# Reworked tail of the last Q-pass group: partial results added into PSUM between products, a separate DVE epilogue, and a finer final store

A Trainium2 kernel in raw Bass, reviewed for correctness before it was run.

## The reference

~~~python
import numpy as np
import jax
import jax.numpy as jnp
def _softmax(x, axis=-1):
    return jax.nn.softmax(x, axis=axis)
def _gelu(x):
    return jax.nn.gelu(x, approximate=True)
def _silu(x):
    return jax.nn.silu(x)
def _sigmoid(x):
    return jax.nn.sigmoid(x)
def _layernorm(x, axis=-1, eps=1e-05):
    m = jnp.mean(x, axis=axis, keepdims=True)
    v = jnp.var(x, axis=axis, keepdims=True)
    return (x - m) / jnp.sqrt(v + eps)
def _scatter_add(tgt, idx, src, axis=0):
    return tgt.at[idx].add(src)
def _segment_sum(src, seg, n):
    return jax.ops.segment_sum(src, seg, n)
kernel_name = 'mk_rec_standalone_d1_rec_r8_78d53a'
def setup_inputs(seed: int=0):
    np.random.seed(seed)
    _w = jnp.asarray
    def _rec_inputs():
        import jax
        import jax.numpy as jnp
        _rk = jax.random.key(seed)
        r_x = -0.000520686 + 1.00062 * jax.random.normal(jax.random.fold_in(_rk, 1), (2048, 512), jnp.float32)
        return r_x
    r_x = _rec_inputs()
    def _L0_rec_setup():
        import jax, jax.numpy as jnp
        import numpy as np
        B, N, H, L = (512, 512, 1024, 8)
        key = jax.random.key(seed)
        k1, k2, k3, k4 = jax.random.split(key, 4)
        x = jax.random.normal(k1, (B, N), dtype=jnp.float32)
        beta = jax.random.uniform(k2, (H, L, N), dtype=jnp.float32)
        bound = 1.0 / np.sqrt(N)
        W = jax.random.uniform(k3, (H, N), minval=-bound, maxval=bound, dtype=jnp.float32)
        b = jax.random.uniform(k4, (H,), minval=-bound, maxval=bound, dtype=jnp.float32)
        return {'x': x, 'beta': beta, 'W': W, 'b': b}
    _L0_rec_all = _L0_rec_setup()
    _L0_rec_in = {k: v for k, v in _L0_rec_all.items() if k in ('beta', 'W', 'b')}
    del _L0_rec_all
    return {'r_x': r_x, 'L0_rec_beta': _L0_rec_in['beta'], 'L0_rec_W': _L0_rec_in['W'], 'L0_rec_b': _L0_rec_in['b']}
def reference(r_x, L0_rec_beta, L0_rec_W, L0_rec_b):
    import jax
    import jax.numpy as jnp
    def _L0_rec_ref(x, beta, W, b):
        import jax, jax.numpy as jnp
        import numpy as np
        B, N, H, L = (512, 512, 1024, 8)
        s = jnp.einsum('bn,hln->bhl', x, beta)
        ssq = jnp.einsum('bn,hln->bhl', x * x, beta * beta)
        fm = 0.5 * jnp.sum(s * s - ssq, axis=-1)
        linear_out = x @ W.T + b
        return fm + linear_out
    y = _L0_rec_ref(r_x, L0_rec_beta, L0_rec_W, L0_rec_b)
    return y
_drawn_inputs = setup_inputs
def setup_inputs(seed=0):
    import zlib
    import numpy as np
    out = dict(_drawn_inputs(seed))
    spreads = {}
    factors = {'L0_rec_W': 64.0, 'L0_rec_b': 64.0}
    for name, (base, spread) in spreads.items():
        noise = np.random.default_rng([zlib.crc32(name.encode()), seed]).standard_normal(out[name].shape)
        drawn = base * np.exp(spread * noise) if base else spread * noise
        out[name] = jnp.asarray(drawn.astype(out[name].dtype))
    for name, factor in factors.items():
        out[name] = (out[name] * factor).astype(out[name].dtype)
    return out
~~~

## The kernel before

This version passed the check below.

Parts that the change does not touch are left out, as marked.

~~~python
from contextlib import ExitStack
import concourse.bass as bass
from concourse import mybir
P = 128
B, N, H, L = 2048, 512, 1024, 8
COLS = 512
PAIRS = B // (2 * P)
HALF = PAIRS // 2
CHUNKS = H * L // (2 * COLS)
CHUNK_H = H // CHUNKS
KP = 2
OPS = 7
WARM_UP = 10
A11, A12, A22, S4, S1, S2, S3 = range(OPS)
A21 = S4
T1, B22, B11, B21, T2, T3, T4 = range(OPS)
B12 = T1
SQUARED = [B12, B11, B22, B21]
W_PASS, Q_PASS = 0, CHUNKS + 1
FIRST_MAIN, FIRST_Q = PAIRS, PAIRS * Q_PASS
GROUPS = PAIRS * (Q_PASS + 1)
DIRECT = 2
SPLIT_ORDER = [T3, B11, T1, B22, T2, B21, T4]
SUM_ORDER = [T3, T1, T2, T4]
FIRST_SPLITS = 9
PREPARED = [2, 3, 4, 5, 6, 7, PAIRS + 6, PAIRS + 7] + list(range(FIRST_Q, GROUPS))
SUMMED_IN = {g: g - 1 if g > FIRST_Q + 1 else g - 2 for g in PREPARED}
SUMMED_IN.update({PAIRS + 6: PAIRS + 3, FIRST_Q: FIRST_Q - 3, FIRST_Q + 1: FIRST_Q - 2})
SQUARED_IN = {g: g - 2 if g > FIRST_Q + 1 else SUMMED_IN[g] for g in PREPARED if g >= FIRST_Q}
SPLIT_IN = {g: g - 1 for g in PREPARED}
SPLIT_IN.update({PAIRS + 6: PAIRS + 4, FIRST_Q: FIRST_Q - 2, FIRST_Q + 1: FIRST_Q - 1})
def order_of(n):
# ... lines 33 to 36 left out
    return list(range(HALF, PAIRS)) + list(range(HALF))
def pair_of(g):
    return order_of(g // PAIRS)[g % PAIRS]
def slot_of(g):
# ... lines 41 to 65 left out
def fm_layer(nc, x_p, beta_p, w_p, bias, out):
# ... lines 67 to 69 left out
    ALU = mybir.AluOpType
    ACT = mybir.ActivationFunctionType
    AX_X = mybir.AxisListType.X
    s_hi_kept = nc.dram_tensor("s_hi_kept", [PAIRS, P, OPS * 256], f32, kind="Internal").ap()
    s_lo_kept = nc.dram_tensor("s_lo_kept", [PAIRS, P, OPS * 256], f32, kind="Internal").ap()
    q_kept = nc.dram_tensor("q_kept", [P, 2, 2, KP, COLS], f32, kind="Internal").ap()
    acc_kept = nc.dram_tensor("acc_kept", [B, H], f32, kind="Internal").ap()
    with ExitStack() as ctx:
        def sb(name, shape, dt=f32):
            return ctx.enter_context(nc.sbuf_tensor(name, shape, dt))
        def sem(name):
            return ctx.enter_context(nc.semaphore(name))
        with ExitStack() as early:
            def early_sb(name, shape):
                return early.enter_context(nc.sbuf_tensor(name, shape, f32))
# ... lines 85 to 102 left out
        banks = [ctx.enter_context(nc.psum_tensor(f"bank{i}", [P, COLS], f32)) for i in range(8)]
# ... lines 104 to 120 left out
        acc_stored = [sem(f"acc_stored{i}") for i in range(2)]
        f_loaded = [sem(f"f_loaded{i}") for i in range(PAIRS)]
        bias_loaded = sem("bias_loaded")
        stored = sem("stored")
        x_squared = sem("x_squared")
        s_summed = sem("s_summed")
# ... lines 127 to 137 left out
        p1_made = sem("p1_made")
        p2_made = sem("p2_made")
        p3_made = sem("p3_made")
        p4_made = sem("p4_made")
        p5_made = sem("p5_made")
        p6_made = sem("p6_made")
        p7_made = sem("p7_made")
        r1_copied = sem("r1_copied")
        r5_copied = sem("r5_copied")
        r7_copied = sem("r7_copied")
        r2_added = sem("r2_added")
        r57_added = sem("r57_added")
        c11_taken = sem("c11_taken")
        c12_added = sem("c12_added")
        c21_added = sem("c21_added")
        c22_added = sem("c22_added")
        squared = sem("squared")
        rows_summed = sem("rows_summed")
        acc_biased = sem("acc_biased")
        acc_added = sem("acc_added")
        p5_taken = sem("p5_taken")
        p7_taken = sem("p7_taken")
        f22_added = sem("f22_added")
        o11_added = sem("o11_added")
        f12_added = sem("f12_added")
        f21_added = sem("f21_added")
        o22_added = sem("o22_added")
        block = ctx.enter_context(nc.Block())
        def as_f32(ap):
            return ap.bitcast(f32)
        def bank(g, product):
            return banks[4 * (g % 2) + product][:, :]
        BANK_A, BANK_B, BANK_E, BANK_D = range(4)
        def x_at(g):
            return s_lo_in[:, slot_of(g), :, :]
        def t_at(n, op):
            return t_hi_in[:, 1, op, :, :] if n == 0 else t_lo_in[:, n % 2, op, :, :]
        def f_at(i):
            if i < 6:
                part = (t_lo_in if i < 3 else t_hi_in)[:, 0, :, :, :].rearrange("p o k c -> p (o k c)")
                return part[:, i % 3 * 2 * H:(i % 3 + 1) * 2 * H].rearrange("p (r h) -> p r h", r=2)
            return cs[:, i % 2, :, :, :].rearrange("p r c h -> p r (c h)")
        def wait_cs_free(engine, g):
            if g < FIRST_MAIN + 2:
                engine.wait_ge(v_stored[g % 2], 32 * (g // 2))
            else:
                engine.wait_ge(rows_summed, g - FIRST_MAIN - 1)
        def squares_at(g):
            return cs[:, g % 2, :, :, :].rearrange("p r c h -> p (r c h)")
        @block.sync
        def _(sp):
# ... lines 189 to 194 left out
            def load_x(g):
                blocks = x_at(g)[:, 0:4, :].rearrange("p b c -> p (b c)")
                sp.dma_start(blocks, x_p[pair_of(g)]).then_inc(x_loaded[slot_of(g)], 16)
            def load_x_part(pair, blocks, loaded):
                sp.dma_start(s_lo_in[:, pair, blocks, :].rearrange("p b c -> p (b c)"),
                             x_p[pair][:, 256 * blocks.start:256 * blocks.stop]).then_inc(loaded, 16)
            def store_s(g):
                sp.wait_ge(s_hi_ready, s_split_place(g))
                sp.wait_ge(s_lo_ready, s_split_place(g))
                slot = slot_of(g)
                sp.dma_start(s_hi_kept[pair_of(g)], as_f32(s_hi[:, slot, :, :].rearrange("p o c -> p (o c)"))
                             ).then_inc(s_stored[slot], 16)
                sp.dma_start(s_lo_kept[pair_of(g)], as_f32(s_lo[:, slot, :, :].rearrange("p o c -> p (o c)"))
                             ).then_inc(s_stored[slot], 16)
            def load_s(g):
                slot = slot_of(g)
                sp.dma_start(as_f32(s_hi[:, slot, :, :].rearrange("p o c -> p (o c)")), s_hi_kept[pair_of(g)]
                             ).then_inc(s_loaded[slot], 16)
                sp.dma_start(as_f32(s_lo[:, slot, :, :].rearrange("p o c -> p (o c)")), s_lo_kept[pair_of(g)]
                             ).then_inc(s_loaded[slot], 16)
            def store_q(n):
# ... lines 216 to 219 left out
            def store_v(g):
                rows = 2 * pair_of(g) * P
                if g < DIRECT:
                    sp.wait_ge(direct_copied, 6 + 2 * g)
                else:
                    sp.wait_ge(c21_added, count(g))
                    sp.wait_ge(c22_added, count(g))
                sp.dma_start(acc_kept[rows + P:rows + 2 * P, :],
                             cs[:, g % 2, 1, :, :].rearrange("p c h -> p (c h)")).then_inc(v_stored[g % 2], 16)
                if g >= DIRECT:
                    sp.wait_ge(c11_taken, count(g))
                    sp.wait_ge(c12_added, count(g))
                sp.dma_start(acc_kept[rows:rows + P, :], cs[:, g % 2, 0, :, :].rearrange("p c h -> p (c h)")
                             ).then_inc(v_stored[g % 2], 16)
            def acc_part(g):
                n, p = g // PAIRS, pair_of(g)
                return acc_kept.rearrange("(t p) h -> p t h", p=P)[:, 2 * p:2 * p + 2,
                                                                   (n - 1) * CHUNK_H:n * CHUNK_H]
            def load_acc(g):
                m = g - FIRST_MAIN
                if g // PAIRS == 1:
                    sp.wait_ge(v_stored[pair_of(g) % 2], 32 * (pair_of(g) // 2 + 1))
                if m >= 2:
                    sp.wait_ge(acc_stored[g % 2], 16 * (m // 2))
                sp.dma_start(acc[:, g % 2, :, :], acc_part(g)).then_inc(acc_loaded[g % 2], 16)
            def store_acc(g):
                sp.wait_ge(acc_added, g - FIRST_MAIN + 1)
                sp.dma_start(acc_part(g), acc[:, g % 2, :, :]).then_inc(acc_stored[g % 2], 16)
            def load_f(i):
                last = FIRST_Q - PAIRS + i
                sp.wait_ge(acc_stored[last % 2], 16 * ((last - FIRST_MAIN) // 2 + 1))
                if i >= 6:
                    sp.wait_ge(rows_summed, FIRST_Q - FIRST_MAIN - 1 + i % 2)
                sp.dma_start(f_at(i), acc_kept.rearrange("(t p) h -> p t h", p=P)[:, 2 * i:2 * i + 2, :]
                             ).then_inc(f_loaded[i], 16)
            def store_rows(g):
                i, rows = g - FIRST_Q, 2 * pair_of(g) * P
                f = f_at(i)
                sp.wait_ge(c12_added, count(g))
                sp.dma_start(out[rows:rows + P, COLS:], f[:, 0, COLS:]).then_inc(stored, 16)
                sp.wait_ge(c21_added, count(g))
                sp.wait_ge(o22_added, i + 1)
                sp.dma_start(out[rows + P:rows + 2 * P, :], f[:, 1, :]).then_inc(stored, 16)
                sp.wait_ge(o11_added, i + 1)
                sp.dma_start(out[rows:rows + P, 0:COLS], f[:, 0, 0:COLS]).then_inc(stored, 16)
            load_x_part(0, slice(0, 2), x0_front_loaded)
            load_first(B11, b11_loaded)
            load_x_part(0, slice(2, 4), x0_rest_loaded)
            load_x_part(1, slice(0, 4), x1_loaded)
            load_first(B21, b21_loaded)
            load_first(B12, b12_loaded)
            load_first(B22, b22_loaded)
            load_x(2)
            load_x(3)
            load_blocks(1)
            sp.dma_start(bias_all[:, :], bias.to_broadcast([P, H])).then_inc(bias_loaded, 16)
            sp.wait_ge(direct_made, 6)
# ... lines 277 to 283 left out
            for g in range(DIRECT, FIRST_MAIN):
# ... lines 285 to 288 left out
                if g + HALF < FIRST_MAIN:
                    sp.wait_ge(p2_made, count(g))
                    sp.wait_ge(s_stored[slot_of(g)], 32)
                    load_x(g + HALF)
            for g in range(FIRST_MAIN, FIRST_Q):
                n, i = g // PAIRS, g % PAIRS
                if n > 1 or i > 0:
                    load_acc(g)
                if i == 0:
                    sp.wait_ge(p2_made, count(g - 1))
                    if n + 1 == Q_PASS:
                        store_q(n)
# ... lines 301 to 303 left out
                if to in PREPARED:
                    sp.wait_ge(p2_made, count(g - 1))
                    if n == 1:
                        sp.wait_ge(s_stored[slot_of(to)], 32)
# ... lines 308 to 315 left out
                if 1 <= i <= HALF and to not in PREPARED:
                    sp.wait_ge(p2_made, count(g - 1))
                    if n == 1 or (n == 2 and slot_of(to) < 2):
                        sp.wait_ge(s_stored[slot_of(to)], 64)
                    load_s(to)
                if n == 1 and i >= 6:
                    store_s(g)
            for g in range(FIRST_Q, GROUPS):
                i = g - FIRST_Q
                if i <= HALF:
                    sp.wait_ge(p2_made, count(g - 1))
                    load_x(g + HALF - 1)
                if i == 0:
                    load_f(0)
                    load_f(1)
                    store_acc(FIRST_Q - 1)
                    for other in range(2, 6):
                        load_f(other)
                if 1 <= i <= 2:
                    load_f(5 + i)
                if i:
                    store_rows(g - 1)
            store_rows(GROUPS - 1)
            sp.wait_ge(stored, 48 * PAIRS)
        @block.tensor
        def _(pe):
            pe.wait_ge(warm_up_ready, 1)
            for _ in range(WARM_UP):
                nc.tensor.matmul(banks[-1][:, :], warm_up[:, 0:P], warm_up, start=True, stop=True)
            def product(to, slot, s_op, hi, lo, k, start, stop, t_ready=None):
                cols = slice(k * P, (k + 1) * P)
                if t_ready:
                    pe.wait_ge(t_hi_ready, t_ready)
                nc.tensor.matmul(to, s_hi[:, slot, s_op, cols], hi[:, k, :],
                                 start=start, stop=False, skip_group_check=True)
                if t_ready:
                    pe.wait_ge(t_lo_ready, t_ready)
                nc.tensor.matmul(to, s_hi[:, slot, s_op, cols], lo[:, k, :],
                                 start=False, stop=False, skip_group_check=True)
                return nc.tensor.matmul(to, s_lo[:, slot, s_op, cols], hi[:, k, :],
                                        start=False, stop=stop, skip_group_check=True)
            def whole(g, place, s_op, t_op, start):
                n = g // PAIRS
                for k in range(KP):
                    ready = t_split_place(n, t_op, k) if g % PAIRS == 0 or g <= DIRECT else None
                    made = product(bank(g, place), slot_of(g), s_op, t_hi[:, n % 2, t_op, :, :],
                                   t_lo[:, n % 2, t_op, :, :], k, start and k == 0, k == KP - 1, ready)
                return made
            def first_product(g, place, s_op, x_split):
                hi, lo = t_hi[:, 0, B11, :, :], t_lo[:, 0, B11, :, :]
                pe.wait_ge(s_hi_ready, x_split)
                for k in range(KP):
                    cols = slice(k * P, (k + 1) * P)
                    pe.wait_ge(t_hi_ready, t_split_place(0, B11, k))
                    nc.tensor.matmul(bank(g, place), s_hi[:, g, s_op, cols], hi[:, k, :],
                                     start=k == 0, stop=False, skip_group_check=True)
                    pe.wait_ge(t_lo_ready, t_split_place(0, B11, k))
                    nc.tensor.matmul(bank(g, place), s_hi[:, g, s_op, cols], lo[:, k, :],
                                     start=False, stop=False, skip_group_check=True)
                pe.wait_ge(s_lo_ready, x_split)
                for k in range(KP):
                    nc.tensor.matmul(bank(g, place), s_lo[:, g, s_op, k * P:(k + 1) * P], hi[:, k, :],
                                     start=False, stop=k == KP - 1, skip_group_check=True)
            first_product(0, BANK_A, A11, 1)
            first_product(0, BANK_D, A21, 2)
            first_product(1, BANK_A, A11, 3)
            first_product(1, BANK_D, A21, 3)
            for g in range(DIRECT):
                whole(g, BANK_A, A12, B21, False).then_inc(direct_made, 1)
                whole(g, BANK_D, A22, B21, False).then_inc(direct_made, 1)
            for g in range(DIRECT):
                for place, s_op in ((BANK_E, A11), (BANK_B, A21)):
                    for k in range(KP):
                        product(bank(g, place), g, s_op, t_lo[:, 1, T2, :, :], t_lo[:, 1, T3, :, :], k,
                                k == 0, k == KP - 1, B12_SPLIT_PLACE)
            for g in range(DIRECT):
                whole(g, BANK_E, A12, B22, False).then_inc(direct_made, 1)
                whole(g, BANK_B, A22, B22, False).then_inc(direct_made, 1)
            def wait_bank(g, place):
                before = g - 2
                if before < DIRECT:
                    pe.wait_ge(direct_copied, {BANK_A: 1, BANK_D: 2, BANK_E: 5, BANK_B: 6}[place] + 2 * before)
                elif place == BANK_A and before >= FIRST_Q:
                    pe.wait_ge(o11_added, before - FIRST_Q + 1)
                else:
                    pe.wait_ge({BANK_A: c11_taken, BANK_B: r2_added, BANK_E: c12_added,
                                BANK_D: c21_added}[place], count(before))
            for g in range(DIRECT, GROUPS):
                n, i = g // PAIRS, g % PAIRS
                if g in PREPARED:
                    pe.wait_ge(s_lo_ready, s_split_place(g))
                elif i >= HALF:
                    pe.wait_ge(s_loaded[slot_of(g)], 32 * (n if slot_of(g) >= 2 else n - 1))
                wait_bank(g, BANK_E)
                whole(g, BANK_E, S1, T1, True).then_inc(p5_made, 1)
                wait_bank(g, BANK_D)
                whole(g, BANK_D, S3, T3, True).then_inc(p7_made, 1)
                wait_bank(g, BANK_A)
                whole(g, BANK_A, A11, B11, True).then_inc(p1_made, 1)
                wait_bank(g, BANK_B)
                whole(g, BANK_B, S2, T2, True).then_inc(p6_made, 1)
                if g <= FIRST_Q:
                    pe.wait_ge(r5_copied, count(g))
                else:
                    pe.wait_ge(p5_taken, g - FIRST_Q)
                whole(g, BANK_E, S4, B22, False).then_inc(p3_made, 1)
                if g <= FIRST_Q:
                    pe.wait_ge(r7_copied, count(g))
                else:
                    pe.wait_ge(p7_taken, g - FIRST_Q)
                whole(g, BANK_D, A22, T4, False).then_inc(p4_made, 1)
                pe.wait_ge(r1_copied, count(g))
                whole(g, BANK_A, A12, B21, False).then_inc(p2_made, 1)
        @block.scalar
        def _(act):
            def split_high(n, op, ks=slice(0, KP)):
                nc.scalar.copy(t_hi[:, n % 2, op, ks, :], t_at(n, op)[:, ks, :]).then_inc(t_hi_ready, 1)
            def square_beta(n, j):
                made = 4 * (n - 1) + j
                if made:
                    act.wait_ge(q_summed, made)
                nc.scalar.activation(ub[:, :, :], t_at(n, SQUARED[j]), ACT.Square).then_inc(beta_squared, 1)
            def wait_summed(n, op):
                act.wait_ge(first_t_summed if n == 1 else t_summed, t_sum_place(n, op))
            def step(n, s):
                if s == 1:
                    act.wait_ge(right_loaded, 16 * n)
                    if n < Q_PASS:
                        square_beta(n, 0)
                    if n == 1:
                        act.wait_ge(t_lo_ready, FIRST_SPLITS)
                    wait_summed(n, T3)
                    split_high(n, T3)
                elif s == 2:
# ... lines 450 to 473 left out
            def split_s(g):
                act.wait_ge(s_summed, s_sum_place(g))
                nc.scalar.copy(s_hi[:, slot_of(g), :, :], x_at(g)).then_inc(s_hi_ready, 1)
            def split_x(pair, blocks):
                nc.scalar.copy(s_hi[:, pair, blocks, :], s_lo_in[:, pair, blocks, :]).then_inc(s_hi_ready, 1)
            def square_x(g):
                act.wait_ge(x_loaded[slot_of(g)], x_loads(g))
                nc.scalar.activation(x_at(g)[:, 0:4, :], x_at(g)[:, 0:4, :], ACT.Square).then_inc(x_squared, 1)
            def copy_direct(number):
# ... lines 483 to 485 left out
                act.wait_ge(direct_made, number + 1)
                nc.scalar.copy(cs[:, g, row, half, :], bank(g, place)).then_inc(direct_copied, 1)
            def copy_r1(g):
                act.wait_ge(p1_made, count(g))
                if g > DIRECT:
                    act.wait_ge(r2_added, count(g - 1))
                nc.scalar.copy(r1[:, :], bank(g, BANK_A)).then_inc(r1_copied, 1)
            def copy_r5(g):
                act.wait_ge(p5_made, count(g))
                if g > DIRECT:
                    act.wait_ge(c22_added, count(g - 1))
                nc.scalar.copy(r5[:, :], bank(g, BANK_E)).then_inc(r5_copied, 1)
            def copy_r7(g):
                act.wait_ge(p7_made, count(g))
                if g > DIRECT:
                    act.wait_ge(r57_added, count(g - 1))
                nc.scalar.copy(r7[:, :], bank(g, BANK_D)).then_inc(r7_copied, 1)
            def take_c11(g):
                act.wait_ge(p2_made, count(g))
                wait_cs_free(act, g)
                if g < FIRST_MAIN:
                    nc.scalar.copy(cs[:, g % 2, 0, 0, :], bank(g, BANK_A)).then_inc(c11_taken, 1)
                else:
                    nc.scalar.activation(cs[:, g % 2, 0, 0, :], bank(g, BANK_A), ACT.Square
                                         ).then_inc(c11_taken, 1)
            def square_rest(g):
                act.wait_ge(c12_added, count(g))
                act.wait_ge(c21_added, count(g))
                act.wait_ge(c22_added, count(g))
                nc.scalar.activation(squares_at(g)[:, COLS:], squares_at(g)[:, COLS:], ACT.Square
# ... lines 516 to 527 left out
            act.wait_ge(b12_loaded, 16)
            nc.scalar.copy(t_lo[:, 1, T2, :, :], t_at(0, B12)).then_inc(t_hi_ready, 1)
            act.wait_ge(b22_loaded, 16)
            split_high(0, B22)
# ... lines 532 to 548 left out
            for g in range(DIRECT, FIRST_Q):
                if g > DIRECT:
                    take_c11(g - 1)
                copy_r5(g)
                if g > FIRST_MAIN:
                    square_rest(g - 1)
                copy_r7(g)
                copy_r1(g)
                for other in groups_for(SQUARED_IN, g):
                    square_x(other)
                for s in steps_in(g):
                    step(g // PAIRS + 1, s)
                for other in groups_for(SUMMED_IN, g):
                    split_s(other)
            take_c11(FIRST_Q - 1)
            copy_r5(FIRST_Q)
            square_rest(FIRST_Q - 1)
            copy_r7(FIRST_Q)
            for g in range(FIRST_Q, GROUPS):
                for other in groups_for(SUMMED_IN, g):
                    split_s(other)
                copy_r1(g)
                for other in groups_for(SQUARED_IN, g):
                    square_x(other)
        @block.vector
        def _(dve):
            nc.vector.memset(warm_up, 0.0).then_inc(warm_up_ready, 1)
            def split_low(n, op, ks=slice(0, KP)):
                dve.wait_ge(t_hi_ready, t_split_place(n, op, ks.stop - 1))
                nc.vector.tensor_tensor(t_lo[:, n % 2, op, ks, :], t_at(n, op)[:, ks, :],
                                        as_f32(t_hi[:, n % 2, op, ks, :]), ALU.subtract
                                        ).then_inc(t_lo_ready, 1)
            def sum_squares(n, j):
                dve.wait_ge(beta_squared, 4 * (n - 1) + j + 1)
                if j == 0 and n > 1:
                    dve.wait_ge(q_stored, 16 * (n - 1))
                right, low = SQUARED[j] in (B12, B22), SQUARED[j] in (B21, B22)
                half = COLS // L
                nc.vector.tensor_reduce(
                    q_part[:, int(low), :, int(right) * half:(int(right) + 1) * half],
                    ub[:, :, :].rearrange("p k (h l) -> p k h l", l=L), AX_X, ALU.add).then_inc(q_summed, 1)
            def sum_t(n, op, left, right):
                nc.vector.tensor_tensor(t_at(n, op), t_at(n, left), t_at(n, right), ALU.subtract
                                        ).then_inc(first_t_summed, 1)
            def sum_step(s):
                if s == 1:
# ... lines 595 to 636 left out
            def sum_s(g):
# ... lines 638 to 641 left out
                else:
                    dve.wait_ge(x_squared, g - FIRST_Q + 1)
                nc.vector.tensor_tensor(at[:, S1, :], at[:, A21, :], at[:, A22, :], ALU.add).then_inc(s_summed, 1)
                nc.vector.tensor_tensor(at[:, S3, :], at[:, A11, :], at[:, A21, :], ALU.subtract
                                        ).then_inc(s_summed, 1)
# ... lines 647 to 656 left out
            def split_x(pair, blocks, made):
                dve.wait_ge(s_hi_ready, made)
                nc.vector.tensor_tensor(s_lo[:, pair, blocks, :], s_lo_in[:, pair, blocks, :],
                                        as_f32(s_hi[:, pair, blocks, :]), ALU.subtract).then_inc(s_lo_ready, 1)
            def add_r2(g):
                dve.wait_ge(p6_made, count(g))
                dve.wait_ge(r1_copied, count(g))
                if g > FIRST_Q:
                    dve.wait_ge(o22_added, g - FIRST_Q)
                elif g > DIRECT:
                    dve.wait_ge(c21_added, count(g - 1))
                    dve.wait_ge(c22_added, count(g - 1))
                nc.vector.tensor_tensor(r2[:, :], bank(g, BANK_B), r1[:, :], ALU.add).then_inc(r2_added, 1)
            def add_c12(g):
                dve.wait_ge(p3_made, count(g))
                dve.wait_ge(r2_added, count(g))
                wait_cs_free(dve, g)
                nc.vector.tensor_tensor(cs[:, g % 2, 0, 1, :], bank(g, BANK_E), r2[:, :], ALU.add
                                        ).then_inc(c12_added, 1)
            def add_c21(g):
                dve.wait_ge(p4_made, count(g))
                wait_cs_free(dve, g)
                nc.vector.tensor_tensor(cs[:, g % 2, 1, 0, :], bank(g, BANK_D), r2[:, :], ALU.add
                                        ).then_inc(c21_added, 1)
            def sum_rows(g):
                m = g - FIRST_MAIN
# ... lines 683 to 691 left out
                nc.vector.scalar_tensor_tensor(acc[:, g % 2, :, :], sums[:, :, :], 0.5, acc[:, g % 2, :, :],
                                               ALU.mult, ALU.add).then_inc(acc_added, 1)
            def add_o11(g):
                i = g - FIRST_Q
                f = f_at(i)
                dve.wait_ge(p2_made, count(g))
                dve.wait_ge(f_loaded[i], 16)
                nc.vector.tensor_tensor(f[:, 0, 0:COLS], bank(g, BANK_A), f[:, 0, 0:COLS], ALU.add
                                        ).then_inc(o11_added, 1)
            split_x(0, slice(0, 2), 1)
            for k in range(KP):
# ... lines 703 to 725 left out
            for g in range(DIRECT, FIRST_MAIN):
# ... lines 727 to 729 left out
                for other in groups_for(SPLIT_IN, g):
                    split_s(other)
                for other in groups_for(SUMMED_IN, g):
                    sum_s(other)
                add_r2(g)
                for s in steps_in(g):
                    sum_step(s)
                add_c12(g)
                add_c21(g)
            for g in range(FIRST_MAIN, FIRST_Q):
                for s in steps_in(g - 1):
                    step((g - 1) // PAIRS + 1, s)
                for other in groups_for(SPLIT_IN, g):
                    split_s(other)
                if g > FIRST_MAIN:
                    sum_rows(g - 1)
                add_r2(g)
                add_c12(g)
                for other in groups_for(SUMMED_IN, g):
                    sum_s(other)
                add_c21(g)
            for g in range(FIRST_Q, GROUPS):
                i = g - FIRST_Q
                f = f_at(i)
                for other in groups_for(SUMMED_IN, g):
                    sum_s(other)
                if i:
                    dve.wait_ge(f_loaded[i], 16)
                    dve.wait_ge(p5_made, count(g))
                    nc.vector.tensor_tensor(f[:, 1, COLS:], bank(g, BANK_E), f[:, 1, COLS:], ALU.add
                                            ).then_inc(p5_taken, 1)
                    dve.wait_ge(p7_made, count(g))
                    dve.wait_ge(p5_taken, i)
                    nc.vector.tensor_tensor(f[:, 1, COLS:], bank(g, BANK_D), f[:, 1, COLS:], ALU.add
                                            ).then_inc(p7_taken, 1)
                    for other in groups_for(SPLIT_IN, g):
                        split_s(other)
                else:
                    sum_rows(g - 1)
                add_r2(g)
                if i:
                    add_o11(g - 1)
                if g == GROUPS - 1:
                    dve.wait_ge(r2_added, count(g))
                    nc.vector.tensor_tensor(f[:, 0, COLS:], f[:, 0, COLS:], r2[:, :], ALU.add).then_inc(f12_added, 1)
                    nc.vector.tensor_tensor(f[:, 1, 0:COLS], f[:, 1, 0:COLS], r2[:, :], ALU.add
                                            ).then_inc(f21_added, 1)
                dve.wait_ge(p3_made, count(g))
                dve.wait_ge(f12_added, i + 1)
                nc.vector.tensor_tensor(f[:, 0, COLS:], bank(g, BANK_E), f[:, 0, COLS:], ALU.add
                                        ).then_inc(c12_added, 1)
                dve.wait_ge(p4_made, count(g))
                dve.wait_ge(f21_added, i + 1)
                nc.vector.tensor_tensor(f[:, 1, 0:COLS], bank(g, BANK_D), f[:, 1, 0:COLS], ALU.add
                                        ).then_inc(c21_added, 1)
            add_o11(GROUPS - 1)
        @block.gpsimd
        def _(pool):
            def sum_t(n, op, left, right):
                nc.gpsimd.tensor_tensor(t_at(n, op), t_at(n, left), t_at(n, right), ALU.subtract
                                        ).then_inc(t_summed, 1)
            def step(n, s):
                if s == 1:
                    pool.wait_ge(right_loaded, 16 * n)
                    sum_t(n, T3, B22, B12)
                elif s == 2:
                    pool.wait_ge(left_loaded, 16 * n)
                    pool.wait_ge(t_summed, t_sum_place(n, T3))
                    if n < Q_PASS:
                        pool.wait_ge(beta_squared, 4 * (n - 1) + 1)
                    sum_t(n, T1, B12, B11)
                elif s == 3:
                    pool.wait_ge(t_summed, t_sum_place(n, T1))
                    sum_t(n, T2, B22, T1)
                elif s == 5:
                    pool.wait_ge(t_summed, t_sum_place(n, T2))
                    sum_t(n, T4, B21, T2)
            for g in range(DIRECT, FIRST_Q):
                n = g // PAIRS
                if n:
                    for s in steps_in(g):
                        step(n + 1, s)
                pool.wait_ge(r5_copied, count(g))
                pool.wait_ge(r7_copied, count(g))
                nc.gpsimd.tensor_tensor(r5[:, :], r5[:, :], r7[:, :], ALU.add).then_inc(r57_added, 1)
                pool.wait_ge(r57_added, count(g))
                pool.wait_ge(r2_added, count(g))
                wait_cs_free(pool, g)
                nc.gpsimd.tensor_tensor(cs[:, g % 2, 1, 1, :], r5[:, :], r2[:, :], ALU.add).then_inc(c22_added, 1)
                if g >= FIRST_MAIN:
                    m = g - FIRST_MAIN
# ... lines 821 to 823 left out
                    part = bias_all[:, None, (n - 1) * CHUNK_H:n * CHUNK_H].to_broadcast([P, 2, CHUNK_H])
                    nc.gpsimd.tensor_tensor(acc[:, g % 2, :, :], acc[:, g % 2, :, :], part, ALU.add
                                            ).then_inc(acc_biased, 1)
            for g in range(FIRST_Q, GROUPS):
                i = g - FIRST_Q
                f = f_at(i)
                if i == 0:
                    pool.wait_ge(r5_copied, count(g))
                    pool.wait_ge(r7_copied, count(g))
                    nc.gpsimd.tensor_tensor(r5[:, :], r5[:, :], r7[:, :], ALU.add).then_inc(r57_added, 1)
                pool.wait_ge(f_loaded[i], 16)
                pool.wait_ge(r2_added, count(g))
                if g < GROUPS - 1:
                    nc.gpsimd.tensor_tensor(f[:, 0, COLS:], f[:, 0, COLS:], r2[:, :], ALU.add).then_inc(f12_added, 1)
                    nc.gpsimd.tensor_tensor(f[:, 1, 0:COLS], f[:, 1, 0:COLS], r2[:, :], ALU.add
                                            ).then_inc(f21_added, 1)
                if i:
                    pool.wait_ge(p7_taken, i)
                else:
                    pool.wait_ge(r57_added, count(g))
                    nc.gpsimd.tensor_tensor(f[:, 1, COLS:], f[:, 1, COLS:], r5[:, :], ALU.add).then_inc(f22_added, 1)
                    pool.wait_ge(f22_added, 1)
                nc.gpsimd.tensor_tensor(f[:, 1, COLS:], f[:, 1, COLS:], r2[:, :], ALU.add).then_inc(o22_added, 1)
def kernel(r_x, L0_rec_beta, L0_rec_W, L0_rec_b):
    import numpy as np
# ... lines 849 to 862 left out
    args = [nc.dram_tensor(name, a.shape, mybir.dt.from_np(a.dtype), kind="ExternalInput").ap()
            for name, a in arrays.items()]
    out = nc.dram_tensor("out", (B, H), mybir.dt.float32, kind="ExternalOutput").ap()
# ... lines 866 to 869 left out
~~~

## The change

The change shortens the tail after the last group's matmuls. VectorE adds the stored `f` blocks into banks E, D and A between each bank's first and second product, so TensorE accumulates the remaining product onto them and each block needs only one add of `r2`, or a plain copy, afterwards. The last C11 block leaves PSUM in two halves, one through VectorE and one through ScalarE. The last rows are stored in four DMAs, each issued when its block is ready.

~~~diff
--- before.py
+++ after.py
@@ -161,8 +161,12 @@
         o11_added = sem("o11_added")
         f12_added = sem("f12_added")
         f21_added = sem("f21_added")
         o22_added = sem("o22_added")
+        e_raised = sem("e_raised")
+        d_raised = sem("d_raised")
+        a_raised = sem("a_raised")
+        o11_copied = sem("o11_copied")
         block = ctx.enter_context(nc.Block())
         def as_f32(ap):
             return ap.bitcast(f32)
         def bank(g, product):
@@ -251,8 +255,20 @@
                 if i >= 6:
                     sp.wait_ge(rows_summed, FIRST_Q - FIRST_MAIN - 1 + i % 2)
                 sp.dma_start(f_at(i), acc_kept.rearrange("(t p) h -> p t h", p=P)[:, 2 * i:2 * i + 2, :]
                              ).then_inc(f_loaded[i], 16)
+            def store_last_rows():
+                i, rows = PAIRS - 1, 2 * pair_of(GROUPS - 1) * P
+                f = f_at(i)
+                sp.wait_ge(o22_added, i + 1)
+                sp.dma_start(out[rows + P:rows + 2 * P, COLS:], f[:, 1, COLS:]).then_inc(stored, 16)
+                sp.wait_ge(c12_added, count(GROUPS - 1))
+                sp.dma_start(out[rows:rows + P, COLS:], f[:, 0, COLS:]).then_inc(stored, 16)
+                sp.wait_ge(c21_added, count(GROUPS - 1))
+                sp.dma_start(out[rows + P:rows + 2 * P, 0:COLS], f[:, 1, 0:COLS]).then_inc(stored, 16)
+                sp.wait_ge(o11_added, i + 1)
+                sp.wait_ge(o11_copied, 1)
+                sp.dma_start(out[rows:rows + P, 0:COLS], f[:, 0, 0:COLS]).then_inc(stored, 16)
             def store_rows(g):
                 i, rows = g - FIRST_Q, 2 * pair_of(g) * P
                 f = f_at(i)
                 sp.wait_ge(c12_added, count(g))
@@ -334,10 +350,10 @@
                 if 1 <= i <= 2:
                     load_f(5 + i)
                 if i:
                     store_rows(g - 1)
-            store_rows(GROUPS - 1)
-            sp.wait_ge(stored, 48 * PAIRS)
+            store_last_rows()
+            sp.wait_ge(stored, 48 * PAIRS + 16)
         @block.tensor
         def _(pe):
             pe.wait_ge(warm_up_ready, 1)
             for _ in range(WARM_UP):
@@ -417,15 +433,21 @@
                 if g <= FIRST_Q:
                     pe.wait_ge(r5_copied, count(g))
                 else:
                     pe.wait_ge(p5_taken, g - FIRST_Q)
+                if g == GROUPS - 1:
+                    pe.wait_ge(e_raised, 1)
                 whole(g, BANK_E, S4, B22, False).then_inc(p3_made, 1)
                 if g <= FIRST_Q:
                     pe.wait_ge(r7_copied, count(g))
                 else:
                     pe.wait_ge(p7_taken, g - FIRST_Q)
+                if g == GROUPS - 1:
+                    pe.wait_ge(d_raised, 1)
                 whole(g, BANK_D, A22, T4, False).then_inc(p4_made, 1)
                 pe.wait_ge(r1_copied, count(g))
+                if g == GROUPS - 1:
+                    pe.wait_ge(a_raised, 1)
                 whole(g, BANK_A, A12, B21, False).then_inc(p2_made, 1)
         @block.scalar
         def _(act):
             def split_high(n, op, ks=slice(0, KP)):
@@ -569,8 +591,11 @@
                     split_s(other)
                 copy_r1(g)
                 for other in groups_for(SQUARED_IN, g):
                     square_x(other)
+            act.wait_ge(p2_made, count(GROUPS - 1))
+            nc.scalar.copy(f_at(PAIRS - 1)[:, 0, COLS // 2:COLS], bank(GROUPS - 1, BANK_A)[:, COLS // 2:]
+                           ).then_inc(o11_copied, 1)
         @block.vector
         def _(dve):
             nc.vector.memset(warm_up, 0.0).then_inc(warm_up_ready, 1)
             def split_low(n, op, ks=slice(0, KP)):
@@ -747,9 +772,9 @@
                 add_c12(g)
                 for other in groups_for(SUMMED_IN, g):
                     sum_s(other)
                 add_c21(g)
-            for g in range(FIRST_Q, GROUPS):
+            for g in range(FIRST_Q, GROUPS - 1):
                 i = g - FIRST_Q
                 f = f_at(i)
                 for other in groups_for(SUMMED_IN, g):
                     sum_s(other)
@@ -768,22 +793,40 @@
                     sum_rows(g - 1)
                 add_r2(g)
                 if i:
                     add_o11(g - 1)
-                if g == GROUPS - 1:
-                    dve.wait_ge(r2_added, count(g))
-                    nc.vector.tensor_tensor(f[:, 0, COLS:], f[:, 0, COLS:], r2[:, :], ALU.add).then_inc(f12_added, 1)
-                    nc.vector.tensor_tensor(f[:, 1, 0:COLS], f[:, 1, 0:COLS], r2[:, :], ALU.add
-                                            ).then_inc(f21_added, 1)
                 dve.wait_ge(p3_made, count(g))
                 dve.wait_ge(f12_added, i + 1)
                 nc.vector.tensor_tensor(f[:, 0, COLS:], bank(g, BANK_E), f[:, 0, COLS:], ALU.add
                                         ).then_inc(c12_added, 1)
                 dve.wait_ge(p4_made, count(g))
                 dve.wait_ge(f21_added, i + 1)
                 nc.vector.tensor_tensor(f[:, 1, 0:COLS], bank(g, BANK_D), f[:, 1, 0:COLS], ALU.add
                                         ).then_inc(c21_added, 1)
-            add_o11(GROUPS - 1)
+            g, i = GROUPS - 1, PAIRS - 1
+            f = f_at(i)
+            def raise_bank(place, row, columns, raised):
+                nc.vector.tensor_tensor(bank(g, place), bank(g, place), f[:, row, columns], ALU.add
+                                        ).then_inc(raised, 1)
+            left, right = slice(0, COLS), slice(COLS, 2 * COLS)
+            add_o11(g - 1)
+            dve.wait_ge(f_loaded[i], 16)
+            dve.wait_ge(p5_made, count(g))
+            nc.vector.tensor_tensor(f[:, 1, right], bank(g, BANK_E), f[:, 1, right], ALU.add).then_inc(p5_taken, 1)
+            raise_bank(BANK_E, 0, right, e_raised)
+            dve.wait_ge(p7_made, count(g))
+            dve.wait_ge(p5_taken, i)
+            nc.vector.tensor_tensor(f[:, 1, right], bank(g, BANK_D), f[:, 1, right], ALU.add).then_inc(p7_taken, 1)
+            raise_bank(BANK_D, 1, left, d_raised)
+            add_r2(g)
+            raise_bank(BANK_A, 0, left, a_raised)
+            dve.wait_ge(p3_made, count(g))
+            dve.wait_ge(r2_added, count(g))
+            nc.vector.tensor_tensor(f[:, 0, right], bank(g, BANK_E), r2[:, :], ALU.add).then_inc(c12_added, 1)
+            dve.wait_ge(p4_made, count(g))
+            nc.vector.tensor_tensor(f[:, 1, left], bank(g, BANK_D), r2[:, :], ALU.add).then_inc(c21_added, 1)
+            dve.wait_ge(p2_made, count(g))
+            nc.vector.tensor_copy(f[:, 0, 0:COLS // 2], bank(g, BANK_A)[:, 0:COLS // 2]).then_inc(o11_added, 1)
         @block.gpsimd
         def _(pool):
             def sum_t(n, op, left, right):
                 nc.gpsimd.tensor_tensor(t_at(n, op), t_at(n, left), t_at(n, right), ALU.subtract
~~~

## The check

The check is the build for the chip, then a run in the instruction-level simulator with its race detector on. The run must end, and the outputs must be finite and agree with the reference within bounds. The ways it can end:

A. it passes
B. a data race: two accesses to the same memory (SBUF, PSUM or DRAM) that nothing orders, a PSUM bank conflict among them
C. a semaphore race: a wait that different increments can meet, or an increment or clear that is not ordered with a wait and can change what the wait sees
D. deadlock or hang: instructions wait on each other for ever, whether the build finds the cycle, the simulator stops, or the run times out
E. NaN or inf turns up in an output or on the way
F. wrong values: finite, but they differ from the reference by more than the check allows
G. a read of memory that was never written or still holds another tile's data, or an access out of bounds
H. the build refuses the kernel: no space, an operand or instruction that the hardware rules do not allow, or a check of the builder such as low-precision accumulation
I. the chip stops the program with an error

## The review, before the run

Constants: PAIRS = 8, FIRST_MAIN = 8, FIRST_Q = 72, GROUPS = 80. The last group is g = 79, i = 7, odd parity, so A, B, E, D are banks 4 to 7. `count` is not shown; it is used as before.

**Final evacuation of bank A (least trusted).** ScalarE does `act.wait_ge(p2_made, count(GROUPS - 1))` and copies `bank(GROUPS - 1, BANK_A)[:, COLS // 2:]`. VectorE does `dve.wait_ge(p2_made, count(g))` and copies `bank(g, BANK_A)[:, 0:COLS // 2]`. No semaphore runs between the two copies.
- They read disjoint columns, 0–255 and 256–511, but of the same 2 KiB bank on all 128 partitions.
- The Trainium skill's PSUM page says two engines on one bank × quadrant collide, ScalarE read against VectorE read included, even at disjoint columns. Separation must be by bank, not by address.
- The overlap is near certain. ScalarE has nothing after `copy_r1(79)` and is parked on `p2_made`. VectorE has one 512-column add after `p4_made`, while P2 is six 512-column matmuls, so it normally arrives before P2 ends too. One increment releases both.
- In the visible old code, two engines reading one bank were always ordered. `copy_r1` and `add_o11` share bank A, but P2 waits for `r1_copied` between them.

**Same-engine write after read on E and D.** The `p5_taken` add reads E, and `raise_bank(BANK_E, ...)` overwrites E next with no wait. D does the same after `p7_taken`. In-order streaming makes this plausible on silicon. Elsewhere the kernel guards such pairs: `add_r2` waits for `c21_added`, and Pool waits for T3 before overwriting B12. A strict detector could object here.

**Accumulating onto raised banks.** P5, P7 and P1 open with `start=True`, setting the written bits on all columns. VectorE writes leave the bits alone, so P3, P4 and P2 with `start=False` add onto the raised values. Each raise has one PSUM input, one SBUF input and fp32 output, which is legal.

**PE against DVE on these banks.** P3 waits for `p5_taken` 7 and `e_raised` 1, P4 for `p7_taken` 7 and `d_raised` 1, P2 for `r1_copied` and `a_raised` 1. The A raise follows `add_r2`, which waits for `r1_copied`, so `r1` holds plain P1. Safe.

**f blocks.** `f_loaded[7]` covers both rows. The overwrites of f[0,right], f[1,left] and f[0,left] follow `p3_made`, `p4_made` and `p2_made`, each transitively after the raise that read the block. Pool skips f12 and f21 for g = 79 and touches f[1,right] only after `p7_taken` 7. Safe.

**Algebra.** C12 = P5 + f + P3 + r2, C21 = P7 + f + P4 + r2, C11 = P1 + f + P2. C22 takes P5 and P7 before the raises. Same sums as before, only reordered.

**Counts.** `o11_added` gets 7 from `add_o11` plus 1 from the copy, against a wait for 8. `p5_taken` and `p7_taken` reach 7. `o22_added` reaches 8. `stored` gets 7·48 + 64 = 400, and the wait is 48·8 + 16 = 400. `f12_added` and `f21_added` lose their eighth increment and also its waiters.

**Deadlock.** `add_o11(78)` needs P2 of 78, whose waits are met in trip 78. `add_r2(79)` needs P6, `r1_copied` and `o22_added` 7, none of which depends on a raise of group 79. SP's `store_rows(78)` is satisfied by `add_o11(78)`. No cycle.

**Dropped calls.** SUMMED_IN and SPLIT_IN have no entry equal to 79 (group 79 is prepared in 78), so leaving the loop early loses no sum or split.

**Final DMAs.** Four disjoint blocks cover both row tiles. The C11 store waits for both `o11_added` and `o11_copied`. Safe.

Chances: A 0.34, B 0.58, C 0.01, D 0.01, E 0.01, F 0.02, G 0.01, H 0.01, I 0.01.

Forecast: B.

## The result

The version failed with a data race.

~~~text
PsumBankConflict: PSUM bank conflict (core 0): Activation READ(bank4) and the earlier DVE READ(bank4) both use PSUM bank 4, partitions 0-31, and nothing orders them: the earlier instruction is DVE instruction #583 and engine Activation is only synchronized with DVE instructions through #580. Two engines may not access one 2048-byte PSUM bank within the same 32-partition quadrant at the same time, reads included and whether or not their bytes overlap (here partitions 0-127 on DVE and 0-127 on Activation): the bank is one single-ported RAM per partition and the hardware does not arbitrate. On trn2 the NEFF runs to completion and NRT reports TRAINIUM_NC_ERROR_TYPE_PSUM_COLLISION (NRT_EXEC_COMPLETED_WITH_ERR, code 1004), a colliding read can return corrupted data and a colliding Activation or DVE write is mostly dropped; measured for every pairing of a PE write, an Activation read or write and a DVE read or write in one block, clean across quadrants and across banks. Order the two with a semaphore wait, or put them on different banks. (neuron-cc's scheduler fences such pairs, in a pass concourse does not run; Tile serializes the accesses to each PSUM bank.)
Prior Instruction I-8232 : DVE TensorCopy wait:S[p2_made]>=78 out=[dt.float32@cs_set+2048:[[4096, 128], [1, 256]]] in=[dt.float32@bank4_set:[[512, 128], [1, 256]]]  update:S[o11_added]++1
Current Instruction I-6385 : ACT TensorCopy wait:S[p2_made]>=78 out=[dt.float32@cs_set+2304:[[4096, 128], [1, 256]]] in=[dt.float32@bank4_set+256:[[512, 128], [1, 256]]]  update:S[o11_copied]++1
~~~

## The repair

A later version passed the same check. Against the failing version:

~~~diff
--- before.py
+++ after.py
@@ -259,19 +259,18 @@
             def store_last_rows():
                 i, rows = PAIRS - 1, 2 * pair_of(GROUPS - 1) * P
                 f = f_at(i)
                 sp.wait_ge(o22_added, i + 1)
                 sp.dma_start(out[rows + P:rows + 2 * P, COLS:], f[:, 1, COLS:]).then_inc(stored, 16)
                 sp.wait_ge(c12_added, count(GROUPS - 1))
                 sp.dma_start(out[rows:rows + P, COLS:], f[:, 0, COLS:]).then_inc(stored, 16)
                 sp.wait_ge(c21_added, count(GROUPS - 1))
                 sp.dma_start(out[rows + P:rows + 2 * P, 0:COLS], f[:, 1, 0:COLS]).then_inc(stored, 16)
-                sp.wait_ge(o11_added, i + 1)
                 sp.wait_ge(o11_copied, 1)
                 sp.dma_start(out[rows:rows + P, 0:COLS], f[:, 0, 0:COLS]).then_inc(stored, 16)
             def store_rows(g):
                 i, rows = g - FIRST_Q, 2 * pair_of(g) * P
                 f = f_at(i)
                 sp.wait_ge(c12_added, count(g))
                 sp.dma_start(out[rows:rows + P, COLS:], f[:, 0, COLS:]).then_inc(stored, 16)
                 sp.wait_ge(c21_added, count(g))
                 sp.wait_ge(o22_added, i + 1)
@@ -587,20 +586,19 @@
             square_rest(FIRST_Q - 1)
             copy_r7(FIRST_Q)
             for g in range(FIRST_Q, GROUPS):
                 for other in groups_for(SUMMED_IN, g):
                     split_s(other)
                 copy_r1(g)
                 for other in groups_for(SQUARED_IN, g):
                     square_x(other)
             act.wait_ge(p2_made, count(GROUPS - 1))
-            nc.scalar.copy(f_at(PAIRS - 1)[:, 0, COLS // 2:COLS], bank(GROUPS - 1, BANK_A)[:, COLS // 2:]
-                           ).then_inc(o11_copied, 1)
+            nc.scalar.copy(f_at(PAIRS - 1)[:, 0, 0:COLS], bank(GROUPS - 1, BANK_A)).then_inc(o11_copied, 1)
         @block.vector
         def _(dve):
             nc.vector.memset(warm_up, 0.0).then_inc(warm_up_ready, 1)
             def split_low(n, op, ks=slice(0, KP)):
                 dve.wait_ge(t_hi_ready, t_split_place(n, op, ks.stop - 1))
                 nc.vector.tensor_tensor(t_lo[:, n % 2, op, ks, :], t_at(n, op)[:, ks, :],
                                         as_f32(t_hi[:, n % 2, op, ks, :]), ALU.subtract
                                         ).then_inc(t_lo_ready, 1)
             def sum_squares(n, j):
@@ -818,20 +816,18 @@
             nc.vector.tensor_tensor(f[:, 1, right], bank(g, BANK_D), f[:, 1, right], ALU.add).then_inc(p7_taken, 1)
             raise_bank(BANK_D, 1, left, d_raised)
             add_r2(g)
             raise_bank(BANK_A, 0, left, a_raised)
             dve.wait_ge(p3_made, count(g))
             dve.wait_ge(r2_added, count(g))
             nc.vector.tensor_tensor(f[:, 0, right], bank(g, BANK_E), r2[:, :], ALU.add).then_inc(c12_added, 1)
             dve.wait_ge(p4_made, count(g))
             nc.vector.tensor_tensor(f[:, 1, left], bank(g, BANK_D), r2[:, :], ALU.add).then_inc(c21_added, 1)
-            dve.wait_ge(p2_made, count(g))
-            nc.vector.tensor_copy(f[:, 0, 0:COLS // 2], bank(g, BANK_A)[:, 0:COLS // 2]).then_inc(o11_added, 1)
         @block.gpsimd
         def _(pool):
             def sum_t(n, op, left, right):
                 nc.gpsimd.tensor_tensor(t_at(n, op), t_at(n, left), t_at(n, right), ALU.subtract
                                         ).then_inc(t_summed, 1)
             def step(n, s):
                 if s == 1:
                     pool.wait_ge(right_loaded, 16 * n)
                     sum_t(n, T3, B22, B12)
~~~

## Which parts matter

Each of these was run through the same check:

- only the part of the repair at lines 268 to 268 (from `sp.wait_ge(o11_added, i + 1)`) of the failing version: failed with a data race, as before
- only the part of the repair at lines 596 to 597 (from `nc.scalar.copy(f_at(PAIRS - 1)[:, 0, COLS // 2:COLS], bank(GROUPS - 1,`) of the failing version: failed with a data race, as before
- only the part of the repair at lines 827 to 828 (from `dve.wait_ge(p2_made, count(g))`) of the failing version: deadlocked ("DeadlockException: Deadlock detected! / simulate(): machine quiescent with 5 timeline(s) still parked — deadlock: /   core 0 I-641: parked on SemWait { wait: SyncWait { sync_type: semaphore, id: 175, ant_name: Some("o11_added"), wait_mode: sem_ge_imm, wait_value: Some(8), wait_reg: None }, receive_overhead_ns: 0 }")
- the repair without its part at lines 268 to 268 (from `sp.wait_ge(o11_added, i + 1)`) of the failing version: deadlocked ("DeadlockException: Deadlock detected! / simulate(): machine quiescent with 5 timeline(s) still parked — deadlock: /   core 0 I-641: parked on SemWait { wait: SyncWait { sync_type: semaphore, id: 175, ant_name: Some("o11_added"), wait_mode: sem_ge_imm, wait_value: Some(8), wait_reg: None }, receive_overhead_ns: 0 }")
- the repair without its part at lines 596 to 597 (from `nc.scalar.copy(f_at(PAIRS - 1)[:, 0, COLS // 2:COLS], bank(GROUPS - 1,`) of the failing version: gave wrong values ("output 0 (2048, 1024): relative error 1.024e-01 (under 2e-2 is asked for); farthest at (1842, 162): 316.0491943359375 for -545.2321166992188")
- the repair without its part at lines 827 to 828 (from `dve.wait_ge(p2_made, count(g))`) of the failing version: failed with a data race, as before

## Why

**The fault.** Two reads of one PSUM bank on two engines are released by the same increment, with nothing between them.

- VectorE: `dve.wait_ge(p2_made, count(g))`, then `nc.vector.tensor_copy(f[:, 0, 0:COLS // 2], bank(g, BANK_A)[:, 0:COLS // 2])`.
- ScalarE: `act.wait_ge(p2_made, count(GROUPS - 1))`, then `nc.scalar.copy(f_at(PAIRS - 1)[:, 0, COLS // 2:COLS], bank(GROUPS - 1, BANK_A)[:, COLS // 2:]`.

For g = 79 the expression `banks[4 * (g % 2) + product]` with BANK_A = 0 gives bank 4, the bank in the message. Both printed instructions carry `wait:S[p2_made]>=78`. Their inputs are `bank4_set` and `bank4_set+256`, 256 columns each, on 128 partitions. Their outputs, `cs_set+2048` and `cs_set+2304`, do not overlap, so the conflict is over the bank alone.

**How the message comes about.** `p2_made` orders TensorE's last product before each copy. It says nothing about one copy against the other.

The tool names the VectorE copy #583 and says ScalarE is synchronized with VectorE only through #580. An indirect edge exists: TensorE waits for `a_raised` before the last product, whose increment releases ScalarE. If waits are not numbered, #580 is that raise of bank A, #581 and #582 are the adds that make C12 and C21, and #583 is the copy. The numbering is not shown, so this identification is a fit.

**The repair.** It has three parts, and the runs show that each is needed.

- Removing VectorE's wait and copy (lines 827 to 828) takes away the second reader. With the other two parts but without this one, the race stays.
- Widening ScalarE's copy to the whole bank (lines 596 to 597) supplies the half that VectorE no longer writes. Without it, columns 0 to 255 of that block keep what `load_f` brought, with no P1 + P2. The run gave wrong values, farthest at (1842, 162), a column of that half.
- Removing `sp.wait_ge(o11_added, i + 1)` (line 268) follows from the lost increment. In code order, SP is the waiter, inside `store_last_rows`, before the wait on `o11_copied`. It asks for 8. The `add_o11` calls for groups 72 to 78 give 7, and the deleted copy was the eighth. With that copy gone and this wait kept, the run deadlocked with `o11_added` at `wait_value: Some(8)`.

Line 268 alone and lines 596 to 597 alone both left the race. Neither is a cure by itself.

This is a cure, not a silencing: after the last product only ScalarE reads bank A, and `p2_made` orders that read after TensorE's writes. The price is the parallel evacuation.

**Not involved.** The repair leaves the three `raise_bank` calls, the new waits in TensorE's stream and the four DMAs of the final store as they were, and it passed. VectorE overwriting E and D right after reading them was therefore not objected to either.

**Alternatives, not run.** ScalarE could wait for `o11_added` 8 before its copy, which serializes the two. Splitting the evacuation by partitions at partition 64 instead of by columns would put the two engines in different quadrants, though each would still stream all 512 columns.

**Not settled.** Whether the two copies overlapped in simulated time is not shown. The message rests on the missing order.

## On a chip

Yes, whenever the two copies overlap, which the shared release by `p2_made` makes likely: the Trainium skill's PSUM page reports a ScalarE read against a VectorE read of one bank and quadrant as a measured trn2 collision, disjoint columns included, with status 1004 and mostly wrong data for the colliding readers. The tool message also names status 1004 and says that a colliding read can return corrupted data. No run of this kernel on a chip is shown.

## The review in hindsight

The forecast was right. The deciding step was to look for an edge between the two readers rather than between each reader and the matmul: "No semaphore runs between the two copies", followed by "disjoint columns, 0–255 and 256–511, but of the same 2 KiB bank on all 128 partitions". The tool message repeats that in its own terms.

Its second suspicion, that a strict detector could object to `raise_bank` overwriting E and D right after the reads, came to nothing: the repaired version keeps those lines and passed. The review left this open, noting that both accesses sit on one engine's in-order stream.

The timing argument ("The overlap is near certain") was not needed for the check, since the message rests on missing order. With no ordering edge found in the code, 0.34 for a pass was too generous.

## What to carry to other kernels

When an evacuation of PSUM is split between VectorE and ScalarE, check the split by bank and 32-partition quadrant, not by column: unordered reads of one bank and quadrant by two engines conflict even when their bytes do not overlap. Two engines waiting for the same producer semaphore are each ordered by that wait after the producer and not against each other. When an instruction is removed to cure a race, recount every wait on the semaphore it incremented and check which engine now writes its output: here the leftover wait for 8 against 7 increments deadlocked, and the unwritten half gave wrong values.
